# A change to a kernel

A Trainium2 kernel in raw Bass. Each change is traced through the code before it is run; then its result is given, and at the end why.

## The inputs

From the reference program:

~~~python
kernel_name = 'mk_dlrm_tower_d1_rec_r8_0fd68d'
~~~

The reference program's inputs, by name, type and shape:

~~~text
dense_ctx: float32 [512, 16]
ids: int32 [512, 32]
tbl_0: float32 [1000, 64]
tbl_1: float32 [1000, 64]
tbl_2: float32 [1000, 64]
tbl_3: float32 [12500, 64]
tbl_4: float32 [125000, 64]
tbl_5: float32 [12500, 64]
tbl_6: float32 [12500, 64]
tbl_7: float32 [1250, 64]
tbl_8: float32 [12500, 64]
tbl_9: float32 [12500, 64]
tbl_10: float32 [12500, 64]
tbl_11: float32 [12500, 64]
tbl_12: float32 [12500, 64]
tbl_13: float32 [12500, 64]
tbl_14: float32 [125000, 64]
tbl_15: float32 [1000, 64]
tbl_16: float32 [1000, 64]
tbl_17: float32 [12500, 64]
tbl_18: float32 [1250, 64]
tbl_19: float32 [12500, 64]
tbl_20: float32 [1250, 64]
tbl_21: float32 [12500, 64]
tbl_22: float32 [12500, 64]
tbl_23: float32 [1250, 64]
tbl_24: float32 [12500, 64]
tbl_25: float32 [1000, 64]
tbl_26: float32 [1000, 64]
tbl_27: float32 [1000, 64]
tbl_28: float32 [1000, 64]
tbl_29: float32 [1000, 64]
tbl_30: float32 [12500, 64]
tbl_31: float32 [12500, 64]
W_top1: float32 [512, 512]
b_top1: float32 [512]
W_top2: float32 [512, 256]
b_top2: float32 [256]
W_top3: float32 [256, 1]
L0_rec_kernel: float32 [64, 496, 64]
~~~

## The kernel

This version passes the check below.

~~~python
import concourse.bass as bass
from concourse import mybir
from contextlib import ExitStack
F32 = mybir.dt.float32
F32R = mybir.dt.float32r
I32 = mybir.dt.int32
MULT = mybir.AluOpType.mult
ADD = mybir.AluOpType.add
SUB = mybir.AluOpType.subtract
IS_EQUAL = mybir.AluOpType.is_equal
NOT_EQUAL = mybir.AluOpType.not_equal
COPY = mybir.ActivationFunctionType.Copy
RELU = mybir.ActivationFunctionType.Relu
P = 128
FEATURES, EMB, BATCH = 32, 64, 512
BTILES = BATCH // P
COUPLES = FEATURES // 2
TABLE_ROWS = (1000, 1000, 1000, 12500, 125000, 12500, 12500, 1250, 12500, 12500, 12500, 12500, 12500, 12500,
              125000, 1000, 1000, 12500, 1250, 12500, 1250, 12500, 12500, 1250, 12500, 1000, 1000, 1000, 1000,
              1000, 12500, 12500)
HOT_COUPLES = (0, 2, 3)
GATHERED = tuple(k for k in range(COUPLES) if k not in HOT_COUPLES)
HOT = 2 * len(HOT_COUPLES)
HOT_ROWS = 1000
HOT_CHUNKS = 8
HOT_PARTS = HOT_ROWS // HOT_CHUNKS
HOT_FEATURES = [n for n in range(FEATURES) if TABLE_ROWS[n] == HOT_ROWS][:HOT]
COLD_FEATURES = [n for n in range(FEATURES) if n not in HOT_FEATURES]
ORDER = [HOT_FEATURES[2 * HOT_COUPLES.index(k) + h] if k in HOT_COUPLES else
         COLD_FEATURES[2 * GATHERED.index(k) + h] for k in range(COUPLES) for h in range(2)]
TILES = [(j, m) for j in range(1, FEATURES) for m in range((j + 1) // 2)]
NTILES = len(TILES)
ROUND = 4
ROUNDS = NTILES // ROUND
CHUNK = 16
CHUNKS = NTILES // CHUNK
CHUNK_ROUNDS = CHUNK // ROUND
BLOCK_ROUNDS = P // (2 * ROUND)
BLOCKS = ROUNDS // BLOCK_ROUNDS
STRIP = 32
PAIRS = FEATURES * (FEATURES - 1) // 2
DENSE = 16
H1, H2 = 512, 256
H1T, H2T = H1 // P, H2 // P
X_SLOTS = 4
M_SLOTS = 3
HOT_SLOTS = 4
K_SLOTS = 3
PROD_SLOTS = 4
BIL_SLOTS = 3
def first_tile(couple):
    return couple * couple
def position(f):
    return 2 * HOT_COUPLES[f // 2] + f % 2
def couple_round(k):
    if k < 3:
        return 0
    slot_free = -(-first_tile(k - M_SLOTS + 1) // ROUND)
    ahead = (first_tile(k) - 12) // ROUND
    return max(slot_free, ahead, couple_round(k - 1) + 1)
def chunk_round(q):
    return max(0, CHUNK_ROUNDS * q - 5)
def high_round(q):
    return max(q > 1, chunk_round(q) - 3)
def z_row(tile, second):
    r = tile // ROUND
    return r // BLOCK_ROUNDS, STRIP * (tile % ROUND) + 2 * (r % BLOCK_ROUNDS) + second
def build(nc, ids, ids_hot, tables, kpairs, dense_rows, w1, b1, w2, b2, w3, out):
    couples_at, chunks_at, high_at = {}, {}, {}
    for k in range(COUPLES):
        couples_at.setdefault(couple_round(k), []).append(k)
    for q in range(CHUNKS):
        chunks_at.setdefault(chunk_round(q), []).append(q)
        high_at.setdefault(high_round(q), []).append(q)
    uses = []
    for r in range(ROUNDS):
        uses += [("hot", k) for k in couples_at.get(r, []) if k in HOT_COUPLES]
        uses += [("tiles", 2 * r), ("tiles", 2 * r + 1)]
    bil_slot = {use: n % BIL_SLOTS for n, use in enumerate(uses)}
    before = {use: uses[n - BIL_SLOTS] for n, use in enumerate(uses) if n >= BIL_SLOTS}
    ctx = ExitStack()
    with ctx:
        def sb(name, shape, dt=F32):
            return ctx.enter_context(nc.sbuf_tensor(name, shape, dt))
        def sem(name):
            return ctx.enter_context(nc.semaphore(name))
        ids_sb = sb("ids_sb", [P, BTILES, FEATURES], I32)
        x_rows = sb("x_rows", [P, X_SLOTS, BTILES, 2 * EMB])
        hot_row = sb("hot_row", [P, HOT_CHUNKS])
        hot_table = sb("hot_table", [P, 2, HOT_CHUNKS, 2, EMB], F32R)
        one_hot = sb("one_hot", [P, HOT_SLOTS, BATCH], F32R)
        ident = sb("ident", [P, P])
        x_t = sb("x_t", [P, COUPLES, BATCH])
        x_split = sb("x_split", [P, 2, 2, BATCH], F32R)
        moving = sb("moving", [P, M_SLOTS, 2, 2, BATCH], F32R)
        k_raw = sb("k_raw", [P, 2, CHUNK // 2 * P])
        k_split = sb("k_split", [P, 2, 2, CHUNK // 2 * P], F32R)
        k_st = sb("k_st", [P, K_SLOTS, CHUNK, P], F32R)
        prod = sb("prod", [P, PROD_SLOTS, 2, BATCH])
        pick = sb("pick", [P, 2 * STRIP - 2])
        late = sb("late", [P, 3, BLOCKS, BATCH])
        z_t = late[:, 0, :, :]
        dense_sb = late[:, 1, :, :]
        w1_sb = late[:, 2, :, :]
        b1_sb = sb("b1_sb", [P, H1T])
        w2_sb = sb("w2_sb", [P, H1T, H2])
        b2_sb = sb("b2_sb", [P, H2T])
        w3_sb = sb("w3_sb", [P, H2T])
        y_sb = sb("y_sb", [1, BATCH])
        early = late[:, :, :, :].rearrange("p a b n -> p (a b) n")
        hot_ids = early[:, 0:HOT, :].bitcast(I32)
        hot_raw = early[:, HOT:2 * HOT, :].rearrange("p f (c e) -> p f c e", e=EMB)
        h2_t = prod[:, 0, :, :]
        h1_t = prod[:, 1:3, :, :].rearrange("p a b n -> p (a b) n")
        bil = ctx.enter_context(nc.psum_tensor("bil", [P, BIL_SLOTS, 2, BATCH], F32))
        z_ps = ctx.enter_context(nc.psum_tensor("z_ps", [P, BATCH], F32))
        t_ps = ctx.enter_context(nc.psum_tensor("t_ps", [P, BATCH], F32))
        ids_in = sem("ids_in")
        weights_in = sem("weights_in")
        zeroed = sem("zeroed")
        pick_zeroed = sem("pick_zeroed")
        ident_ready = sem("ident_ready")
        pick_ready = sem("pick_ready")
        gathered = [sem(f"gathered{i}") for i in range(X_SLOTS)]
        rows_numbered = sem("rows_numbered")
        hot_in = [sem(f"hot_in{f}") for f in range(HOT)]
        hot_high = sem("hot_high")
        hot_low = sem("hot_low")
        hot_made = sem("hot_made")
        hot_used = sem("hot_used")
        hot_added = sem("hot_added")
        transposed = sem("transposed")
        x_high = sem("x_high")
        x_ready = sem("x_ready")
        x_low = sem("x_low")
        moving_ready = sem("moving_ready")
        k_in = [sem(f"k_in{i}") for i in range(2)]
        k_high = sem("k_high")
        k_low = sem("k_low")
        k_placed = [sem(f"k_placed{i}") for i in range(K_SLOTS)]
        bil_done = sem("bil_done")
        prod_done = sem("prod_done")
        summed = sem("summed")
        z_copied = sem("z_copied")
        h1_sum = sem("h1_sum")
        h1_ready = sem("h1_ready")
        h2_sum = sem("h2_sum")
        h2_ready = sem("h2_ready")
        y_sum = sem("y_sum")
        y_ready = sem("y_ready")
        y_out = sem("y_out")
        block = ctx.enter_context(nc.Block())
        @block.gpsimd
        def _(pool):
            pool.wait_ge(zeroed, 1)
            nc.gpsimd.affine_select(out=ident[:, :], in_=ident[:, :], compare_op=NOT_EQUAL, fill=1.0,
                                    base=0, pattern=[[-1, P]], channel_multiplier=1).then_inc(ident_ready, 1)
            nc.gpsimd.iota(hot_row[0:HOT_PARTS, :], pattern=[[1, HOT_CHUNKS]], base=0,
                           channel_multiplier=HOT_CHUNKS,
                           allow_small_or_imprecise_dtypes=True).then_inc(rows_numbered, 1)
            pool.wait_ge(ids_in, 16)
            for n, k in enumerate(GATHERED):
                if n >= X_SLOTS:
                    pool.wait_ge(transposed, n - X_SLOTS + 1)
                for half in range(2):
                    for c in range(BTILES):
                        nc.gpsimd.indirect_dma_start(
                            x_rows[:, n % X_SLOTS, c, half * EMB:(half + 1) * EMB], None, tables[2 * k + half],
                            bass.IndirectOffsetOnAxis(ap=ids_sb[:, c, 2 * k + half:2 * k + half + 1], axis=0),
                        ).then_inc(gathered[n % X_SLOTS], 16)
        @block.sync
        def _(sp):
            sp.dma_start(ids_sb[:, :, :], ids).then_inc(ids_in, 16)
            def load_hot(f):
                sp.dma_start(hot_ids[0:HOT_PARTS, f, :],
                             ids_hot[f:f + 1, :].broadcast_to([HOT_PARTS, BATCH])).then_inc(hot_in[f], 16)
                sp.dma_start(hot_raw[0:HOT_PARTS, f, :, :],
                             tables[position(f)].rearrange("(p c) e -> p c e", c=HOT_CHUNKS)).then_inc(hot_in[f], 16)
            for f in range(HOT):
                load_hot(f)
                if f == 1:
                    sp.dma_start(k_raw[:, 0, :], kpairs[0, :, :]).then_inc(k_in[0], 16)
            sp.dma_start(k_raw[:, 1, :], kpairs[1, :, :]).then_inc(k_in[1], 16)
            half = CHUNK // 2
            for q in range(CHUNKS):
                if q == 4:
                    sp.wait_ge(hot_low, HOT)
                    sp.wait_ge(hot_made, HOT_CHUNKS * HOT)
                    for dst, src in ((dense_sb, dense_rows), (w1_sb, w1), (b1_sb[:, :], b1),
                                     (w2_sb[:, :, :], w2), (b2_sb[:, :], b2), (w3_sb[:, :], w3)):
                        sp.dma_start(dst, src).then_inc(weights_in, 16)
                sp.wait_ge(k_high, q + 1)
                sp.wait_ge(k_low, q + 1)
                if q + 2 < CHUNKS:
                    sp.dma_start(k_raw[:, q % 2, :], kpairs[q + 2, :, :]).then_inc(k_in[q % 2], 16)
                if q >= K_SLOTS:
                    sp.wait_ge(bil_done, (q - K_SLOTS + 1) * CHUNK // 2)
                for tiles in range(2):
                    for part in range(2):
                        sp.dma_start(
                            k_st[part * EMB:(part + 1) * EMB, q % K_SLOTS, tiles * half:(tiles + 1) * half, :].bitcast(F32),
                            k_split[tiles * EMB:(tiles + 1) * EMB, q % 2, part, :].bitcast(F32).rearrange(
                                "p (t n) -> p t n", t=half),
                        ).then_inc(k_placed[q % K_SLOTS], 16)
            sp.wait_ge(y_ready, 1)
            sp.dma_start(out, y_sb[:, :]).then_inc(y_out, 16)
            sp.wait_ge(y_out, 16)
        @block.scalar
        def _(act):
            def split_k(q):
                act.wait_ge(k_in[q % 2], 16 * (q // 2 + 1))
                if q >= 2:
                    act.wait_ge(k_placed[(q - 2) % K_SLOTS], 64 * ((q - 2) // K_SLOTS + 1))
                nc.scalar.activation(k_split[:, q % 2, 0, :], k_raw[:, q % 2, :], COPY).then_inc(k_high, 1)
            def split_table(f):
                act.wait_ge(hot_in[f], 32)
                if f >= 2:
                    act.wait_ge(hot_used, HOT_CHUNKS * (f - 1))
                nc.scalar.activation(hot_table[0:HOT_PARTS, f % 2, :, 0, :], hot_raw[0:HOT_PARTS, f, :, :],
                                     COPY).then_inc(hot_high, 1)
            def wait_for_slot(k):
                if k >= M_SLOTS:
                    act.wait_ge(bil_done, (first_tile(k - M_SLOTS + 1) - 1) // 2 + 1)
                    if k - M_SLOTS in HOT_COUPLES:
                        act.wait_ge(hot_added, 2 * HOT_COUPLES.index(k - M_SLOTS) + 2)
            def prepare_hot(f):
                k = HOT_COUPLES[f // 2]
                slot = bil_slot["hot", k]
                act.wait_ge(hot_used, HOT_CHUNKS * (f + 1))
                wait_for_slot(k)
                for part in range(2):
                    for copy in range(2):
                        last = nc.scalar.activation(
                            moving[copy * EMB:(copy + 1) * EMB, k % M_SLOTS, f % 2, part, :],
                            bil[part * EMB:(part + 1) * EMB, slot, f % 2, :], COPY)
                last.then_inc(moving_ready, 1)
            def prepare_x(k):
                n = GATHERED.index(k)
                act.wait_ge(transposed, n + 1)
                s = n % 2
                if n >= 2:
                    act.wait_ge(x_low, n - 1)
                nc.scalar.activation(x_split[:, s, 0, :], t_ps[:, :], COPY).then_inc(x_high, 1)
                wait_for_slot(k)
                for feature in range(2):
                    rows = slice(feature * EMB, (feature + 1) * EMB)
                    for part in range(2):
                        if part == 0:
                            act.wait_ge(x_high, n + 1)
                        else:
                            act.wait_ge(x_low, n + 1)
                        for copy in range(2):
                            last = nc.scalar.activation(
                                moving[copy * EMB:(copy + 1) * EMB, k % M_SLOTS, feature, part, :],
                                x_split[rows, s, part, :].bitcast(F32), COPY)
                    last.then_inc(moving_ready, 1)
                    if feature == 0:
                        nc.scalar.activation(x_t[:, k, :], t_ps[:, :], COPY).then_inc(x_ready, 1)
            split_table(0)
            split_table(1)
            for r in range(ROUNDS):
                for q in high_at.get(r, []):
                    split_k(q)
                for k in couples_at.get(r, []):
                    if k in GATHERED:
                        prepare_x(k)
                        continue
                    for f in range(2 * HOT_COUPLES.index(k), 2 * HOT_COUPLES.index(k) + 2):
                        if f + 2 < HOT:
                            split_table(f + 2)
                        prepare_hot(f)
            act.wait_ge(weights_in, 16 * 6)
            for n in range(H1T):
                act.wait_ge(h1_sum, n + 1)
                nc.scalar.activation(h1_t[:, n, :], bil[:, n // 2, n % 2, :], RELU,
                                     bias=b1_sb[:, n:n + 1]).then_inc(h1_ready, 1)
            for n in range(H2T):
                act.wait_ge(h2_sum, n + 1)
                nc.scalar.activation(h2_t[:, n, :], bil[:, 2, n, :], RELU, bias=b2_sb[:, n:n + 1]).then_inc(h2_ready, 1)
            act.wait_ge(y_sum, 1)
            nc.scalar.activation(y_sb[:, :], t_ps[0:1, :], COPY).then_inc(y_ready, 1)
        @block.vector
        def _(dve):
            nc.vector.memset(ident[:, :], 0.0).then_inc(zeroed, 1)
            nc.vector.memset(pick[:, :], 0.0).then_inc(pick_zeroed, 1)
            dve.wait_ge(pick_zeroed, 1)
            nc.vector.memset(pick[0:EMB, STRIP - 2:STRIP - 1], 1.0)
            nc.vector.memset(pick[EMB:P, STRIP - 1:STRIP], 1.0).then_inc(pick_ready, 1)
            def split_k(q):
                dve.wait_ge(k_high, q + 1)
                nc.vector.tensor_tensor(k_split[:, q % 2, 1, :], k_raw[:, q % 2, :],
                                        k_split[:, q % 2, 0, :].bitcast(F32), SUB).then_inc(k_low, 1)
            def make_hot(f):
                dve.wait_ge(hot_high, f + 1)
                nc.vector.tensor_tensor(hot_table[0:HOT_PARTS, f % 2, :, 1, :], hot_raw[0:HOT_PARTS, f, :, :],
                                        hot_table[0:HOT_PARTS, f % 2, :, 0, :].bitcast(F32), SUB).then_inc(hot_low, 1)
                if f == 0:
                    dve.wait_ge(rows_numbered, 1)
                for c in range(HOT_CHUNKS):
                    made = f * HOT_CHUNKS + c
                    if made >= HOT_SLOTS:
                        dve.wait_ge(hot_used, made - HOT_SLOTS + 1)
                    nc.vector.tensor_scalar(one_hot[0:HOT_PARTS, made % HOT_SLOTS, :], hot_ids[0:HOT_PARTS, f, :],
                                            hot_row[0:HOT_PARTS, c:c + 1], None, IS_EQUAL).then_inc(hot_made, 1)
            def add_hot(f):
                rows = slice(f % 2 * EMB, f % 2 * EMB + EMB)
                k = HOT_COUPLES[f // 2]
                dve.wait_ge(moving_ready, position(f) + 1)
                nc.vector.tensor_tensor(x_t[rows, k, :], moving[EMB:P, k % M_SLOTS, f % 2, 0, :].bitcast(F32),
                                        moving[EMB:P, k % M_SLOTS, f % 2, 1, :].bitcast(F32),
                                        ADD).then_inc(hot_added, 1)
            def split_x(k):
                n = GATHERED.index(k)
                s = n % 2
                dve.wait_ge(x_high, n + 1)
                if n >= 2:
                    dve.wait_ge(moving_ready, 2 * GATHERED[n - 2] + 2)
                nc.vector.tensor_tensor(x_split[:, s, 1, :], t_ps[:, :],
                                        x_split[:, s, 0, :].bitcast(F32), SUB).then_inc(x_low, 1)
            starts = {first_tile(m + 1) - 1 for m in range(COUPLES)}
            def multiply(g):
                dve.wait_ge(bil_done, g + 1)
                if g >= PROD_SLOTS:
                    dve.wait_ge(summed, (g - PROD_SLOTS) // 2 + 1)
                for tile in (2 * g, 2 * g + 1):
                    m = TILES[tile][1]
                    if tile in starts:
                        if m in GATHERED:
                            dve.wait_ge(x_ready, GATHERED.index(m) + 1)
                        else:
                            dve.wait_ge(hot_added, 2 * HOT_COUPLES.index(m) + 2)
                slot = bil_slot["tiles", g]
                ma, mb = TILES[2 * g][1], TILES[2 * g + 1][1]
                if mb == ma + 1:
                    nc.vector.tensor_tensor(prod[:, g % PROD_SLOTS, :, :], bil[:, slot, :, :],
                                            x_t[:, ma:ma + 2, :], MULT).then_inc(prod_done, 1)
                else:
                    nc.vector.tensor_tensor(prod[:, g % PROD_SLOTS, 0, :], bil[:, slot, 0, :],
                                            x_t[:, ma, :], MULT)
                    nc.vector.tensor_tensor(prod[:, g % PROD_SLOTS, 1, :], bil[:, slot, 1, :],
                                            x_t[:, mb, :], MULT).then_inc(prod_done, 1)
            def finish_block(g):
                dve.wait_ge(summed, BLOCK_ROUNDS * (g + 1))
                if g == 0:
                    dve.wait_ge(weights_in, 16 * 6)
                nc.vector.tensor_tensor(z_t[:, g, :], z_ps[:, :], dense_sb[:, g, :], ADD).then_inc(z_copied, 1)
            prepared = []
            waiting = []
            for r in range(ROUNDS):
                for q in chunks_at.get(r, []):
                    if q > 1:
                        split_k(q)
                late_splits = []
                for k in couples_at.get(r, []) + [k for k in couples_at.get(r + 1, []) if k in HOT_COUPLES]:
                    if k in HOT_COUPLES:
                        for f in (2 * HOT_COUPLES.index(k), 2 * HOT_COUPLES.index(k) + 1):
                            if f >= HOT or f in prepared:
                                continue
                            prepared.append(f)
                            make_hot(f)
                            waiting.append(f)
                            if len(waiting) > 1:
                                add_hot(waiting.pop(0))
                            if f < 2:
                                split_k(f)
                    elif first_tile(k) // ROUND <= r:
                        split_x(k)
                    else:
                        late_splits.append(k)
                while waiting:
                    add_hot(waiting.pop(0))
                if r % BLOCK_ROUNDS == 1 and r > 1:
                    finish_block(r // BLOCK_ROUNDS - 1)
                multiply(2 * r)
                for k in late_splits:
                    split_x(k)
                multiply(2 * r + 1)
            finish_block(BLOCKS - 1)
        @block.tensor
        def _(pe):
            def wait_for_banks(*use):
                kind, n = before.get(use, (None, None))
                if kind == "tiles":
                    pe.wait_ge(prod_done, n + 1)
                if kind == "hot":
                    pe.wait_ge(moving_ready, 2 * n + 2)
            def look_up(f):
                pe.wait_ge(hot_low, f + 1)
                slot = bil_slot["hot", HOT_COUPLES[f // 2]]
                if f % 2 == 0:
                    wait_for_banks("hot", HOT_COUPLES[f // 2])
                for c in range(HOT_CHUNKS):
                    made = f * HOT_CHUNKS + c
                    pe.wait_ge(hot_made, made + 1)
                    nc.tensor.matmul(
                        bil[:, slot, f % 2, :], hot_table[0:HOT_PARTS, f % 2, c, :, :].rearrange("p a e -> p (a e)"),
                        one_hot[0:HOT_PARTS, made % HOT_SLOTS, :], start=(c == 0), stop=(c == HOT_CHUNKS - 1),
                    ).then_inc(hot_used, 1)
            def transpose(k):
                n = GATHERED.index(k)
                slot = n % X_SLOTS
                pe.wait_ge(gathered[slot], 16 * 2 * BTILES * (n // X_SLOTS + 1))
                if n >= 1:
                    pe.wait_ge(x_ready, n)
                    pe.wait_ge(x_low, n)
                for c in range(BTILES):
                    last = nc.tensor.transpose(t_ps[:, c * P:(c + 1) * P], x_rows[:, slot, c, :], ident[:, :])
                last.then_inc(transposed, 1)
            def contract(g):
                slot = bil_slot["tiles", g]
                wait_for_banks("tiles", g)
                for t in range(2):
                    tile = 2 * g + t
                    j = TILES[tile][0]
                    for part in range(2):
                        last = nc.tensor.matmul(
                            bil[:, slot, t, :], k_st[:, tile // CHUNK % K_SLOTS, tile % CHUNK, :],
                            moving[:, j // 2 % M_SLOTS, j % 2, part, :], start=(part == 0), stop=(part == 1))
                last.then_inc(bil_done, 1)
            def sum_round(r):
                g, s = r // BLOCK_ROUNDS, r % BLOCK_ROUNDS
                pe.wait_ge(prod_done, 2 * r + 2)
                if s == 0 and g >= 1:
                    pe.wait_ge(z_copied, g)
                for c in range(ROUND):
                    last = nc.tensor.matmul(
                        z_ps[c * STRIP:(c + 1) * STRIP, :],
                        pick[:, STRIP - 2 - 2 * s:2 * STRIP - 2 - 2 * s],
                        prod[:, (2 * r + c // 2) % PROD_SLOTS, c % 2, :],
                        start=(s == 0), stop=(s == BLOCK_ROUNDS - 1), tile_position=(0, c * STRIP))
                last.then_inc(summed, 1)
            pe.wait_ge(ident_ready, 1)
            pe.wait_ge(pick_ready, 1)
            ready = 0
            for r in range(ROUNDS):
                for k in couples_at.get(r, []):
                    if k in HOT_COUPLES:
                        look_up(2 * HOT_COUPLES.index(k))
                        look_up(2 * HOT_COUPLES.index(k) + 1)
                    else:
                        transpose(k)
                if r % CHUNK_ROUNDS == 0:
                    q = r // CHUNK_ROUNDS
                    pe.wait_ge(k_placed[q % K_SLOTS], 64 * (q // K_SLOTS + 1))
                for g in (2 * r, 2 * r + 1):
                    need = max(TILES[2 * g][0], TILES[2 * g + 1][0]) + 1
                    if need > ready:
                        pe.wait_ge(moving_ready, need)
                        ready = need
                    contract(g)
                if r >= 1:
                    sum_round(r - 1)
            sum_round(ROUNDS - 1)
            pe.wait_ge(weights_in, 16 * 6)
            pe.wait_ge(z_copied, BLOCKS - 1)
            for n in range(H1T):
                cols = slice(n * P, (n + 1) * P)
                for g in range(BLOCKS - 1):
                    nc.tensor.matmul(bil[:, n // 2, n % 2, :], w1_sb[:, g, cols], z_t[:, g, :],
                                     start=(g == 0), stop=False)
            pe.wait_ge(z_copied, BLOCKS)
            for n in range(H1T):
                nc.tensor.matmul(bil[:, n // 2, n % 2, :], w1_sb[:, BLOCKS - 1, n * P:(n + 1) * P],
                                 z_t[:, BLOCKS - 1, :], start=False, stop=True).then_inc(h1_sum, 1)
            for n in range(H1T):
                pe.wait_ge(h1_ready, n + 1)
                for m in range(H2T):
                    last = nc.tensor.matmul(bil[:, 2, m, :], w2_sb[:, n, m * P:(m + 1) * P], h1_t[:, n, :],
                                            start=(n == 0), stop=(n == H1T - 1))
                    if n == H1T - 1:
                        last.then_inc(h2_sum, 1)
            for m in range(H2T):
                pe.wait_ge(h2_ready, m + 1)
                last = nc.tensor.matmul(t_ps[0:1, :], w3_sb[:, m:m + 1], h2_t[:, m, :],
                                        start=(m == 0), stop=(m == H2T - 1))
            last.then_inc(y_sum, 1)
def kernel(**inputs):
    import numpy as np
    import concourse.bacc as bacc
    from concourse.bass_utils import run_bass_kernel_spmd
    first, second = np.triu_indices(FEATURES, k=1)
    number = {(int(i), int(j)): n for n, (i, j) in enumerate(zip(first, second))}
    def pair(tile, h):
        j, m = TILES[tile]
        if 2 * m + h == j:
            return PAIRS, False
        a, b = ORDER[2 * m + h], ORDER[j]
        return number[min(a, b), max(a, b)], b < a
    weight = np.asarray(inputs["L0_rec_kernel"])
    both = np.concatenate([weight.transpose(1, 0, 2), weight.transpose(1, 2, 0), np.zeros((1, EMB, EMB), weight.dtype)])
    pairs = [pair(t, h) for t in range(NTILES) for h in range(2)]
    padded = both[[2 * PAIRS if n == PAIRS else n + PAIRS * turned for n, turned in pairs]].transpose(1, 0, 2)
    kpairs = padded.reshape(EMB, CHUNKS, 2, CHUNK // 2 * P).transpose(1, 2, 0, 3).reshape(
        CHUNKS, P, CHUNK // 2 * P)
    w1 = np.asarray(inputs["W_top1"])
    row_of = np.full((BLOCKS, P), PAIRS)
    for t in range(NTILES):
        for h in range(2):
            row_of[z_row(t, h)] = pair(t, h)[0]
    dense_of = np.full((BLOCKS, P), DENSE)
    paddings = [z_row(t, 1) for t, (j, m) in enumerate(TILES) if 2 * m + 1 == j]
    for d, at in enumerate(paddings):
        row_of[at], dense_of[at] = PAIRS + d, d
    w1_rows = w1[row_of]
    dense = np.asarray(inputs["dense_ctx"]).T
    dense_rows = np.concatenate([dense, np.zeros((1, BATCH), dense.dtype)], axis=0)[dense_of]
    ids = np.asarray(inputs["ids"])[:, ORDER]
    arrays = {
        "ids": ids.reshape(BTILES, P, FEATURES).transpose(1, 0, 2),
        "ids_hot": ids[:, [position(f) for f in range(HOT)]].T,
        **{f"tbl_{n}": np.asarray(inputs[f"tbl_{n}"]) for n in range(FEATURES)},
        "kpairs": kpairs,
        "dense_rows": dense_rows.transpose(1, 0, 2),
        "w1": w1_rows.transpose(1, 0, 2),
        "b1": np.asarray(inputs["b_top1"]).reshape(H1T, P).T,
        "w2": np.asarray(inputs["W_top2"]).reshape(H1T, P, H2).transpose(1, 0, 2),
        "b2": np.asarray(inputs["b_top2"]).reshape(H2T, P).T,
        "w3": np.asarray(inputs["W_top3"]).reshape(H2T, P).T,
    }
    nc = bacc.Bacc("TRN2", target_bir_lowering=False, num_devices=1)
    aps = {}
    for name in list(arrays):
        array = np.ascontiguousarray(arrays.pop(name))
        arrays[name + "_dram"] = array
        aps[name] = nc.dram_tensor(name + "_dram", array.shape, mybir.dt.from_np(array.dtype),
                                   kind="ExternalInput").ap()
    out = nc.dram_tensor("out_dram", (BATCH, 1), F32, kind="ExternalOutput").ap()
    build(nc, aps["ids"], aps["ids_hot"], [aps[f"tbl_{n}"] for n in ORDER], aps["kpairs"], aps["dense_rows"],
          aps["w1"], aps["b1"], aps["w2"], aps["b2"], aps["w3"], out.rearrange("b o -> o b"))
    result = run_bass_kernel_spmd(nc, [arrays], core_ids=[0])
    return result.results[0]["out_dram"]
~~~

## The check

Each version is built for the chip and then run in the instruction-level simulator with its race detector on. The run must end, and the outputs must be finite and agree with the reference within bounds. A version can fail by a data race, a semaphore race, a deadlock, NaN or inf, wrong values, a read of memory that it has not written, or a refusal by the build. The simulator fills memory that was never written with NaN and refuses most reads of bytes that still belong to an earlier tile. The race detector takes semaphore waits and drains, with what follows from them, as order. Queue order serves between TensorE's matmuls and transposes, except in the row-tile case below; on another engine it does not order a compute instruction's write after an earlier compute instruction's read, whatever the distance. It also counts as data races, when nothing orders them, two engines on one PSUM bank and 32-partition quadrant, reads included; two matmuls from different row tiles of one tiling mode into one bank and quadrant; and two Pool instructions in which different Q7 cores both read or both write the same 16 partitions, the cores being counted from each operand's start partition. A wait on an engine's compute instruction covers its earlier compute instructions. Most reads of SBUF or PSUM bytes last written under another tensor's name are refused, padding included.

## Change 1, to the kernel above

~~~diff
--- before.py
+++ after.py
@@ -18,7 +18,7 @@
 TABLE_ROWS = (1000, 1000, 1000, 12500, 125000, 12500, 12500, 1250, 12500, 12500, 12500, 12500, 12500, 12500,
               125000, 1000, 1000, 12500, 1250, 12500, 1250, 12500, 12500, 1250, 12500, 1000, 1000, 1000, 1000,
               1000, 12500, 12500)
-HOT_COUPLES = (0, 2, 3)
+HOT_COUPLES = (1, 2)
 GATHERED = tuple(k for k in range(COUPLES) if k not in HOT_COUPLES)
 HOT = 2 * len(HOT_COUPLES)
 HOT_ROWS = 1000
~~~

### Trace

1. The diff has one hunk.
`HOT_COUPLES` goes from (0, 2, 3) to (1, 2).
It alters `GATHERED`, `HOT`, `ORDER`, the `hot_ids`/`hot_raw` views, `bil_slot`, the waits on `hot_added`, `x_ready` and `moving_ready`, and the host arrays.

2. Sizes and tables.
`HOT` = 4 and `GATHERED` = (0, 3, 4, ..., 15), 14 couples.
Hot features are 0, 1, 2, 15, all of 1000 rows.
`position(f)` gives 2, 3, 4, 5, exactly where `ORDER` puts them, and the other 28 positions take the 28 cold features.
`ids_hot`, `tables` and `kpairs` all derive from `ORDER`, so the host follows.

3. Do the views in `late` still fit and stay ordered?
NTILES = 256, ROUNDS = 64, BLOCKS = 4, so `early` has 12 rows.
`hot_ids` takes 0..3 (under `z_t`), `hot_raw` 4..7 (under `dense_sb`), and 8..11 stay free until `w1`.
At q == 4 the loads wait for `hot_low` 4 and `hot_made` 32, which are the full totals. `hot_low` 4 follows `hot_high` 4, so both readers of `hot_raw` are done.
`z_t` overwrites `hot_ids` only after `weights_in` 96, itself after `hot_made` 32. Closed.

4. Which couple enters in which round?
`couple_round` gives 0, 0, 0, 1, 2, 3, 6 for k = 0..6, unchanged.
ACT finishes couples in k order, so `moving_ready` reaches 2 after couple 0, then 3, 4, 5, 6 for the hot features. `add_hot` waits `position(f) + 1` = 3, 4, 5, 6, an exact match.

5. Can round 0 deadlock now that a gathered couple leads?
PE: `transpose(0)`, then `look_up(0..3)`. ACT: tables 0 and 1, `split_k` 0 and 1, then `prepare_x(0)`, whose part 1 needs `x_low` 1.
DVE starts with `split_x(0)`, since 0 // 4 <= 0. It needs only `x_high` 1, which ACT gives before waiting on `x_low`.
DVE then runs `make_hot(0)`, `split_k(0)`, `make_hot(1)`, `add_hot(0)`, `split_k(1)`, `make_hot(2)`, `add_hot(1)`, `make_hot(3)`, `add_hot(2)`, `add_hot(3)`.
`make_hot(1)` needs `hot_high` 2, already produced. `make_hot(2)` needs 3: `split_table(2)` waits `hot_used` 8, supplied by `look_up(0)`. `split_table(3)` waits 16, supplied by `look_up(1)`, before `add_hot(1)` needs `moving_ready` 4.
No cycle.

6. PSUM slots.
Uses are hot 1 → 0, hot 2 → 1, tiles 0 → 2, tiles 1 → 0, tiles 2 → 1, tiles 3 → 2.
`contract(1)` waits `moving_ready` 4 and `contract(2)` waits 6, so ACT's reads of slots 0 and 1 are done. `contract(3)` waits `prod_done` 1.
The two features of a hot couple use different banks.
The rotation ends at another slot after 130 uses; the tower's writes follow `sum_round(63)`, which waits `prod_done` 128, so every product has left `bil`. Closed.

7. Reuse of `moving`.
Couple 3 takes slot 0 from couple 0: `bil_done` 1 covers tile 0, the only matmul use of j = 1. `add_hot` no longer reads that slot.
Couple 4 waits `bil_done` 2 and `hot_added` 2; couple 5 waits `bil_done` 5 and `hot_added` 4. These cover `add_hot` 0..1 and 2..3.

8. Gathered couples now fall in rounds 0, 1, 2, 3. Does a late split starve PE?
Round 1: `split_x(3)` runs after `multiply(2)`, which needs group 2 (tiles 4, 5; `moving_ready` 5, already present). It meets `x_high` 2, posted by ACT before `wait_for_slot`.
Round 2: `transpose(4)` needs `x_ready` 2 and `x_low` 2, both from couple 3. `contract(4)` needs `moving_ready` 7, couple 3 feature 0. Then `multiply(4)` permits `split_x(4)`.
Round 3: `split_x(5)` waits `moving_ready` 8 = 2·3 + 2, and `contract(6)` needs 8. Round 4 needs 9, from couple 4.
Progress continues.

9. Are `t_ps` and `x_split` reused safely?
Each next transpose waits the previous `x_ready` and `x_low`, covering ACT's last and DVE's only read. ACT's copy to `x_t` follows its wait on `x_low`, so the two readers never share the bank.
Does ACT's write of `x_split` slot 0 for n = 2 follow its own reads for n = 0? `transposed` 3 follows `x_ready` 2, a later ACT instruction than those reads. For DVE's part, `moving_ready` 2 orders it. Closed.

10. Reads of `x_t`.
Tile 0 waits `x_ready` 1, tile 3 `hot_added` 2, tile 8 `hot_added` 4, tile 15 `x_ready` 2, tile 24 `x_ready` 3. Each matches the first use of its m. `multiply(1)` reads `x_t[:, 0:2]` after both waits.

11. Completion counts of DMAs.
`gathered` is indexed by n and refilled only after `transposed`; `hot_in[f]` waits both loads' 32. The Trainium skill says only the full count means landed, and both waits use it.

12. No fault was found. The riskiest new access is couple 3's late split in round 1, feeding PE in round 2; `pe.wait_ge(x_low, n)` and `elif first_tile(k) // ROUND <= r` close it. The forecast is a pass.

Verdict before the run: it passes the check (chance of passing: 93 in 100).

### Result

The version passed the check.

## Why change 1 passed

A near version deadlocked:

~~~text
DeadlockException: Deadlock detected!
simulate(): machine quiescent with 14 timeline(s) still parked — deadlock:
  Core 0: DVE waits for ACT, ACT waits for DVE.
  Core 0: DVE is stuck at I-970 (TensorTensor, kernel.py:309): moving_ready (Sem124) is 4 and must be >= 7. ACT I-599 (Activation, kernel.py:253) would add 1, but comes 1 instruction after I-598, where ACT is stuck; 27 more instructions would add to it.
  Core 0: ACT is stuck at I-598 (Activation, kernel.py:253): x_low (Sem123) is 1 and must be >= 2. DVE I-978 (TensorTensor, kernel
~~~

From that version to this one:

~~~diff
--- before.py
+++ after.py
@@ -19,5 +19,5 @@
               125000, 1000, 1000, 12500, 1250, 12500, 1250, 12500, 12500, 1250, 12500, 1000, 1000, 1000, 1000,
               1000, 12500, 12500)
-HOT_COUPLES = (0, 3)
+HOT_COUPLES = (1, 2)
 GATHERED = tuple(k for k in range(COUPLES) if k not in HOT_COUPLES)
 HOT = 2 * len(HOT_COUPLES)
~~~

The riskiest place is the DVE's `late_splits` list beside its look-ahead at hot couples of round r + 1. `while waiting:` drains every `add_hot` before any late split. `last.then_inc(moving_ready, 1)` is counted in couple order on ACT. Both rules are in the code.

With (0, 3), round 0 holds couples 0, 1, 2, and the look-ahead adds hot couple 3. Gathered couple 2 has `first_tile` 4, so `elif first_tile(k) // ROUND <= r` sends it to `late_splits`. `add_hot(2)` then waits for `moving_ready` 7 (`position(2) + 1`). ACT has posted 4, for couples 0 and 1, and waits in `prepare_x(2)` for `x_low` 2, which the deferred `split_x(2)` would post. The message shows those values: 4 against 7, and 1 against 2.

With (1, 2), both hot couples are in round 0, so the look-ahead adds nothing. Couple 0 has `first_tile` 0 and is split at once, before any `add_hot`. Those need `moving_ready` 3 to 6, from couples 0, 1 and 2, with no gathered couple deferred ahead of them. Couple 3 is the first late split, in round 1, when no `add_hot` remains. The original (0, 2, 3) was protected because couple 2 was itself hot.

On a chip. No chip run of this version is shown, and a pass in the simulator leaves that open.

The trace in hindsight. The forecast was right. Step 5 decided it: it lists the DVE order with `split_x(0)` first and runs both engines' waits through all four hot features. Step 4 supplies the matching counts 3, 4, 5, 6, and step 8 shows that the late splits for couples 3, 4 and 5 block nobody. The trace never named the look-ahead term `couples_at.get(r + 1, [])`, which is what makes (0, 3) fail; its listed order is right because that term holds no hot couple here. The pass settles its ordering doubts for the simulator only. No step rested on left-out lines.

To carry over. When a change alters which couples are hot, list each round's DVE order, look-ahead included, and check that no `add_hot` waits for a `moving_ready` count that lies behind a gathered couple whose split is deferred.
